# A change to a kernel

A Trainium2 kernel in raw Bass. Each change is traced through the code before it is run; then its result is given, and at the end why.

## The inputs

From the reference program:

~~~python
kernel_name = 'mk_adj_preln_d4_adj_128_38d3dd'
~~~

The reference program's inputs, by name, type and shape:

~~~text
x: float32 [64, 256, 128]
adj: float32 [256, 256]
L0_gnn_b_lin: float32 [256]
L0_gnn_a: float32 [256]
L1_gnn_Wi: float32 [128, 128]
L1_gnn_bi: float32 [128]
L1_gnn_We: float32 [256, 1]
L1_gnn_be: float32 [1]
L1_gnn_Wn: float32 [256, 128]
L1_gnn_bn: float32 [128]
L1_gnn_Wm: float32 [256, 128]
L1_gnn_bm: float32 [128]
L2_gnn_q: float32 [128, 128]
L2_gnn_k: float32 [128, 128]
L2_gnn_v: float32 [128, 128]
L3_gnn_w3_w: float32 [128, 256]
L3_gnn_w3_b: float32 [128]
L3_gnn_u3_w: float32 [128, 128]
L3_gnn_u3_b: float32 [128]
L3_gnn_w4_w: float32 [128, 256]
L3_gnn_w4_b: float32 [128]
L3_gnn_w5_w: float32 [128, 256]
L3_gnn_w5_b: float32 [128]
L3_gnn_u5_w: float32 [128, 128]
L3_gnn_u5_b: float32 [128]
~~~

## The kernel

This version passes the check below. Parts that the changes do not touch are left out, as marked.

~~~python
from contextlib import ExitStack
import concourse.bass as bass
from concourse import mybir
F32 = mybir.dt.float32
ALU = mybir.AluOpType
ACT = mybir.ActivationFunctionType
AXIS = mybir.AxisListType
P = 128
N = 256
NB = N // P
E = 256
EC = E // P
NEG_SLOPE0 = 0.2
# ... lines 14 to 17 left out
GROUPS = 4
ROWS = P // GROUPS
LOTS_B = EC * ROWS
LOTS = 2 * LOTS_B
BLOCKS = GROUPS * NB
RING = 8
ROUNDS = LOTS // RING
LEAD = 3
POST = dict(score=5, exp=6, transpose=10, copy=11, aggregate=12, tanh=14, residual=15)
PRE = dict(stats=40, norm=43, transpose=46, copy=49, project=57, evacuate=61)
# ... lines 28 to 31 left out
LN3 = dict(stats=2, norm=5, transpose=9, copy=10)
L3_AT, L3_PERIOD = 12, 22
L3 = dict(message=0, copy=2, gates=4, reset=7, update=9, candidate=10, z_gate=12, tanh=13, state=15, transpose=18, back=20)
# ... lines 35 to 45 stand in the diff
    for half in (0, LOTS_B):
        put(vector, POST, half, score=7, transpose=1.5, residual=3.4)
# ... lines 48 to 56 stand in the diff
    put(scalar, L2, 0, copy=9.6, tanh=9.6, exp=9.5)
# ... lines 58 to 74 stand in the diff
        for at in (POST["score"], POST["transpose"], PRE["stats"]):
            spare[half + at] += 1
    for at in (LN1["stats"], LN2["stats"], LN3["stats"], L1["elu"], L1["recv_elu"], L2["residual"]):
        spare[at] += 1
    for s in range(STEPS):
# ... lines 80 to 85 stand in the diff
    PAIRS = BATCHES // 2
    x_rows = x.rearrange("b (r p) d -> b p r d", p=P)
    out_rows = out.rearrange("b (r p) d -> b p r d", p=P)
# ... lines 89 to 96 left out
        def at(self, per_turn, more):
            if self.it is None:
                return per_turn * self.m + more
            return self.it * per_turn + (2 * per_turn + more)
    def need(eng, sem, value):
        if isinstance(value, int) and value <= 0:
            return
        eng.wait_ge(sem, value)
# ... lines 105 to 111 left out
    with ExitStack() as ctx:
        def sb(name, shape):
            return ctx.enter_context(nc.sbuf_tensor(name, shape, F32))
        def bank(name):
            return ctx.enter_context(nc.psum_tensor(name, [P, 512], F32))
        def sem(name):
            return ctx.enter_context(nc.semaphore(name))
        ident = sb("ident", [P, P])
# ... lines 120 to 123 left out
        A = sb("A", [P, NB, N])
        AT = sb("AT", [P, NB, N])
        a_col = sb("a_col", [P, EC])
        a_lin = sb("a_lin", [P, EC])
# ... lines 128 to 135 stand in the diff
        Wi = sb("Wi", [P, P])
        We = sb("We", [P, 2])
        be = sb("be", [P, 1])
        We_tgt_wide = sb("We_tgt_wide", [P, P])
        Wn = sb("Wn", [P, 2, P])
        Wm = sb("Wm", [P, 2, P])
        bm_half = sb("bm_half", [1, P])
        cols = sb("cols", [P, 7])
        bias3 = sb("bias3", [P, 3])
        raw2 = sb("raw2", [P, 2, P])
        Wv = sb("Wv", [P, P])
# ... lines 147 to 151 left out
        qT, kT, u3T, u5T_half = (turned[:, n, :] for n in range(4))
        X0 = sb("X0", [P, 2, NB, P])
# ... lines 154 to 160 stand in the diff
        mv0 = sb("mv0", [P, NB, 2])
        var0 = sb("var0", [P, NB])
# ... lines 163 to 187 left out
        h1T = sb("h1T", [P, 2 * N])
        exp1 = sb("exp1", [P, 2 * N])
        xhT = sb("xhT", [P, 2 * N])
        xh = sb("xh", [P, 4, P])
        src_bias = sb("src_bias", [P, 4])
        edge = sb("edge", [P, 2, NB, N])
        aggT = sb("aggT", [P, 2 * N])
        selfT = sb("selfT", [P, 2 * N])
        exp1r = sb("exp1r", [P, 2 * N])
        recvT = sb("recvT", [P, 2 * N])
        h2T = sb("h2T", [P, 2 * N])
        YT = sb("YT", [P, 2 * N])
        HV = sb("HV", [P, 4, P + 1])
# ... lines 201 to 208 left out
        rh = sb("rh", [P, 2 * N])
        cand = sb("cand", [P, 2 * N])
# ... lines 211 to 217 stand in the diff
        gp_const, dve_const, pe_const = sem("gp_const"), sem("dve_const"), sem("pe_const")
# ... lines 219 to 228 stand in the diff
        ln_stats = [sem(f"ln{n}_stats") for n in (1, 2, 3)]
        ln_mv = [sem(f"ln{n}_mv") for n in (1, 2, 3)]
        ln_eps = [sem(f"ln{n}_eps") for n in (1, 2, 3)]
        ln_rstd = [sem(f"ln{n}_rstd") for n in (1, 2, 3)]
        ln_shift = [sem(f"ln{n}_shift") for n in (1, 2, 3)]
        h_ready = [sem(f"h{n}_ready") for n in (1, 2, 3)]
        hT_psum = [sem(f"h{n}T_psum") for n in (1, 2, 3)]
        hT_ready = [sem(f"h{n}T_ready") for n in (1, 2, 3)]
        xh_psum, xh_exp, xh_min, xhT_ready = (sem(n) for n in "xh_psum xh_exp xh_min xhT_ready".split())
        edge_psum, src_ready, xh_ready, edge_tanh, edge_ready = (sem(n) for n in "edge_psum src_ready xh_ready edge_tanh edge_ready".split())
        agg1_psum, aggT_ready, selfT_ready = (sem(n) for n in "agg1_psum aggT_ready selfT_ready".split())
        recv_psum, recv_exp, recv_min, recvT_ready = (sem(n) for n in "recv_psum recv_exp recv_min recvT_ready".split())
        out1_psum, x2_ready = sem("out1_psum"), sem("x2_ready")
        y_psum, yT_ready, hv_ready, logit_psum, tanh2_ready = (sem(n) for n in "y_psum yT_ready hv_ready logit_psum tanh2_ready".split())
        exp2_ready, weight2_ready, agg2_psum, inv2_ready, x3_ready = (sem(n) for n in "exp2_ready weight2_ready agg2_psum inv2_ready x3_ready".split())
        x3_held = sem("x3_held")
        m_psum, mT_ready, r_psum, tr_ready, rh_ready, z_psum, tz_ready = (sem(n) for n in "m_psum mT_ready r_psum tr_ready rh_ready z_psum tz_ready".split())
        cand_psum, cand_ready, diff_ready, gated_ready = (sem(n) for n in "cand_psum cand_ready diff_ready gated_ready".split())
        state_ready, state_psum, state_back = (sem(n) for n in "state_ready state_psum state_back".split())
        out_ready, out_stored = sem("out_ready"), sem("out_stored")
# ... lines 249 to 258 left out
        def _(sp):
            def load(dst, src, done=loaded_rest):
                sp.dma_start(dst, src, allow_slow_non_contiguous=True).then_inc(done, 16)
            sp.sem_inc(out_stored, 16)
# ... lines 263 to 303 left out
        def _(gp):
            gp.memset(ident[:], 0.0).then_inc(gp_const, 1)
# ... lines 306 to 311 stand in the diff
                gp.tensor_tensor(minus_mean_, mean, minus_one[:, 0:width], ALU.mult)
                gp.tensor_tensor(eps_var, var_, eps[:, 0:width], ALU.add).then_inc(sem_eps, 1)
                gp.wait_ge(sem_eps, value)
                gp.tensor_tensor(rstd_, eps_var, minus_half[:, 0:width], ALU.pow).then_inc(sem_rstd, 1)
                gp.wait_ge(sem_rstd, value)
                gp.tensor_tensor(shift_, minus_mean_, rstd_, ALU.mult).then_inc(sem_shift, 1)
            def pre(value):
                norm_factors(mv0[:, :, 0], mv0[:, :, 1], var0[:], rstd0[:], minus_mean0[:], shift0[:], NB,
                             pre_mv, pre_eps, pre_rstd, pre_shift, value)
# ... lines 321 to 330 stand in the diff
                        if t == ln["stats"] and runs:
                            norm(n, turn)
            run_turns(gp, body)
        @block.vector
        def _(dve):
            def constant(ins, step, done=dve_const):
                ins.then_inc(done, 1)
                dve.wait_ge(done, step)
            def setup_layer0():
                constant(dve.memset(a_window[:], 0.0), 2)
                dve.wait_ge(loaded, 16 * LOADS0)
                dve.tensor_scalar(a_window[:, :, ROWS - 1:ROWS], a_col[:].unsqueeze(2), 1.0 - NEG_SLOPE0, None, ALU.mult)
# ... lines 343 to 353 stand in the diff
                    dve.memset(ones[:], 1.0)
                    dve.memset(HV[:, :, P:P + 1], 1.0)
                    dve.tensor_copy(We_tgt_wide[:], We[:, 1:2].to_broadcast([P, P]))
# ... lines 357 to 363 left out
                if t == SETUP_REST["vector_turned"]:
                    dve.wait_ge(pe_rest_const, 1)
                    dve.tensor_copy(turned[:, 0:3], R1[:, 0:3 * P].rearrange("p (n k) -> p n k", n=3))
                    dve.tensor_scalar(turned[:, 3], R1[:, 3 * P:4 * P], 0.5, None, ALU.mult)
                    constant(dve.tensor_copy(W345[:], R0[:, 0:3 * P].rearrange("p (n k) -> p n k", n=3)), 5, dve_rest_const)
                    constant(dve.tensor_tensor(W345[:, 0], W345[:, 0], W345[:, 1], ALU.subtract), DVE_REST_TURNED, dve_rest_const)
# ... lines 370 to 422 stand in the diff
                                                        lin_i[:, y, r:r + 1], ALU.subtract, ALU.add)
                    last.then_inc(exp_bias_ready, 1)
# ... lines 425 to 431 stand in the diff
                    dve.wait_ge(tanh0_ready, value)
                    dve.scalar_tensor_tensor(X1[:, NB * y:NB * y + NB], tanh0[:], 0.5, X0[:, y], ALU.mult,
                                             ALU.add).then_inc(x1_ready, 1)
            def stats(t, ln, n, src, pair):
                if t == ln["stats"]:
# ... lines 437 to 443 stand in the diff
                        last = dve.bn_aggr(mv[:, n, r], st[:, n, r])
                    last.then_inc(ln_mv[n], 1)
# ... lines 446 to 452 stand in the diff
                pair = turn.at(1, 0)
                if t == LN1["stats"]:
# ... lines 455 to 461 stand in the diff
                if t == L1["mask"]:
                    dve.wait_ge(edge_tanh, pair)
                    for y in range(2):
                        last = dve.scalar_tensor_tensor(edge[:, y], edge[:, y], 1.0, maskT[:], ALU.add, ALU.mult)
                    last.then_inc(edge_ready, 1)
                if t == L1["agg_copy"]:
# ... lines 468 to 474 stand in the diff
                                      ALU.add).then_inc(x2_ready, 1)
            def layer2(t, turn):
# ... lines 477 to 480 left out
                if t == L2["mask"]:
                    dve.wait_ge(exp2_ready, pair)
                    dve.tensor_tensor(weight2[:], weight2[:], AT[:].unsqueeze(1).to_broadcast([P, 2, NB, N]),
# ... lines 484 to 497 stand in the diff
            def layer3(t, turn):
                pair = turn.at(1, -1)
                if t == LN3["stats"]:
# ... lines 501 to 505 left out
                for cols_, blocks_, _, gates, step, _ in layer3_parts(turn, s):
                    if p == L3["update"]:
                        dve.wait_ge(tr_ready, step)
                        dve.scalar_tensor_tensor(rh[:, cols_], tr[:, cols_], 1.0, h3T[:, cols_], ALU.add, ALU.mult).then_inc(rh_ready, 1)
# ... lines 510 to 521 stand in the diff
                    if p == L3["back"] and s == STEPS - 1:
                        dve.wait_ge(state_psum, step)
                        dve.wait_ge(out_stored, turn.at(32, -48))
                        dve.tensor_tensor(OUT[:, blocks_], rows(gates[:, cols_]), X3_held[:, blocks_], ALU.add).then_inc(out_ready, 1)
# ... lines 526 to 550 left out
        def _(act):
            def blocks(turn, t):
                y, p = divmod(t, LOTS_B)
                row, c = divmod(p, EC)
                place, rnd = t % RING, t // RING
# ... lines 556 to 566 stand in the diff
                    act.wait_ge(pre_shift, value)
                    for r in range(NB):
                        last = act.activation(H0[:, y, r], X0[:, y, r], ACT.Relu, bias=shift0[:, r:r + 1], scale=rstd0[:, r:r + 1])
                    last.then_inc(h0_ready, 1)
                if p == PRE["copy"]:
# ... lines 572 to 582 stand in the diff
                    for r in range(NB):
                        last = act.activation(prob[:, r], S[y][:, r * N:(r + 1) * N], ACT.Exp, bias=exp_bias[:, r:r + 1],
                                              accum_out=row_sum[:, r:r + 1])
                    last.then_inc(prob_ready, 1)
                if p == POST["copy"]:
                    act.wait_ge(probT_psum, value)
                    act.activation(probT[:], PB[:].rearrange("p (r i) -> p r i", r=NB), ACT.Copy).then_inc(probT_ready, 1)
                if p == POST["tanh"]:
                    act.wait_ge(attn_psum, value)
                    act.wait_ge(half_inv_ready, value)
# ... lines 593 to 601 left out
            def layer1(t, turn):
                pair = turn.at(1, 0)
                norm(t, LN1, 0, X1, h1, pair)
                if t == LN1["copy"]:
                    act.wait_ge(hT_psum[0], pair)
# ... lines 607 to 616 stand in the diff
                        for r in range(NB):
                            n = NB * y + r
                            last = act.activation(edge[:, y, r], S[1][:, y * N:(y + 1) * N], ACT.Tanh,
                                                  bias=src_bias[:, n:n + 1], scale=0.5)
# ... lines 621 to 643 stand in the diff
                if t == L2["exp"]:
                    act.wait_ge(tanh2_ready, pair)
                    act.activation(weight2[:], logit2[:], ACT.Exp, scale=LOGIT_BOUND2).then_inc(exp2_ready, 1)
            def layer3(t, turn):
                pair = turn.at(1, -1)
                norm(t, LN3, 2, X3_held, h3, pair)
                if t == LN3["copy"]:
                    act.wait_ge(hT_psum[2], pair)
                    act.activation(h3T[:], R0[:], ACT.Copy).then_inc(hT_ready[2], 1)
# ... lines 653 to 655 left out
                for cols_, blocks_, messages, gates, step, _ in layer3_parts(turn, s):
                    if p == L3["copy"]:
                        act.wait_ge(m_psum, step)
                        act.activation(mT[:, cols_], messages[:, cols_], ACT.Copy).then_inc(mT_ready, 1)
                    if p == L3["reset"]:
                        act.wait_ge(r_psum, step)
                        act.activation(tr[:, cols_], gates[:, cols_], ACT.Tanh, bias=bias3[:, 1:2], scale=0.5).then_inc(tr_ready, 1)
                    if p == L3["z_gate"]:
                        act.wait_ge(z_psum, step)
                        act.activation(tz[:, cols_], gates[:, cols_], ACT.Tanh, bias=bias3[:, 0:1], scale=0.5).then_inc(tz_ready, 1)
                    if p == L3["tanh"]:
                        act.wait_ge(cand_psum, step)
                        act.activation(cand[:, cols_], messages[:, cols_], ACT.Tanh, bias=bias3[:, 2:3]).then_inc(cand_ready, 1)
                    if p == L3["back"] and s < STEPS - 1:
                        act.wait_ge(state_psum, step)
                        act.activation(h3[:, blocks_], rows(gates[:, cols_]), ACT.Copy).then_inc(state_back, 1)
# ... lines 672 to 692 left out
        def _(pe):
            def mm(dst, lhsT, rhs, start=True, stop=True):
                return pe.matmul(dst, lhsT, rhs, start=start, stop=stop)
            def setup_layer0():
                pe.wait_ge(gp_const, 2)
                pe.wait_ge(loaded, 16 * LOADS0)
                for j in range(NB):
                    for i in range(NB):
# ... lines 701 to 711 stand in the diff
                    pe.wait_ge(loaded_rest, 16 * LOADS_REST)
                    for n, w in enumerate((raw2[:, 0], raw2[:, 1], rawu[:, 0], rawu[:, 1])):
                        pe.transpose(R1[:, n * P:(n + 1) * P], w, ident[:])
# ... lines 715 to 718 left out
                if t == SETUP_REST["product"]:
                    pe.wait_ge(dve_rest_const, DVE_REST_TURNED)
                    mm(R0[:, 0:P], qT, kT).then_inc(pe_rest_const, 1)
                if t == SETUP_REST["ready"]:
                    pe.wait_ge(dve_rest_const, DVE_REST_ALL)
            def lot(turn, t):
                y, p = divmod(t, LOTS_B)
                row, c = divmod(p, EC)
                place, rnd = t % RING, t // RING
                if p == 0:
                    need(pe, prob_ready, turn.at(2, y - 1))
                    if y == 0:
                        need(pe, x3_ready, turn.at(1, -1))
# ... lines 732 to 744 stand in the diff
                last.then_inc(freed[place], 1)
            def pre(p, y, value, bank_read=None):
                if p == PRE["transpose"]:
                    pe.wait_ge(h0_ready, value)
# ... lines 749 to 751 left out
                if p == PRE["project"]:
                    pe.wait_ge(h0T_ready, value)
                    if bank_read is not None:
# ... lines 755 to 764 stand in the diff
                    for j in range(NB):
                        for i in range(NB):
                            last = pe.transpose(PB[:, j * N + i * P:j * N + (i + 1) * P], prob[:, i, j * P:(j + 1) * P], ident[:])
                    last.then_inc(probT_psum, 1)
                if p == POST["aggregate"]:
                    pe.wait_ge(probT_ready, value)
# ... lines 771 to 774 left out
            def turn_blocks(n, bank_):
                for r in range(4):
                    last = pe.transpose(bank_[:, r * P:(r + 1) * P], (h1, h2, h3)[n][:, r], ident[:])
                last.then_inc(hT_psum[n], 1)
            def layer1(t, turn):
                pair = turn.at(1, 0)
                if t == LN1["transpose"]:
                    pe.wait_ge(h_ready[0], pair)
# ... lines 783 to 812 stand in the diff
                        mm(S[1][:, n * P:(n + 1) * P], ones[0:1, :], bm_half[:], True, False)
                        mm(S[1][:, n * P:(n + 1) * P], recvT[:, n * P:(n + 1) * P], Wm[:, 0], False, False)
                        last = mm(S[1][:, n * P:(n + 1) * P], xhT[:, n * P:(n + 1) * P], Wm[:, 1], False, True)
                    last.then_inc(out1_psum, 1)
            def layer2(t, turn):
# ... lines 818 to 842 stand in the diff
                                          HV[:, NB * y + r], r == 0, r == NB - 1)
                    last.then_inc(agg2_psum, 1)
            def layer3(t, turn):
# ... lines 846 to 852 left out
                for cols_, blocks_, messages, gates, step, back in layer3_parts(turn, s):
                    if p == L3["message"]:
                        if s == 0:
                            pe.wait_ge(hT_ready[2], pair)
# ... lines 857 to 862 left out
                    if p == L3["gates"]:
                        pe.wait_ge(mT_ready, step)
                        mm(gates[:, cols_], W345[:, 1], mT[:, cols_], True, False)
                        mm(gates[:, cols_], u3T, h3T[:, cols_], False, True).then_inc(r_psum, 1)
                        mm(messages[:, cols_], W345[:, 2], mT[:, cols_], True, False)
                    if p == L3["candidate"]:
                        pe.wait_ge(tr_ready, step)
                        pe.matmul(gates[:, cols_], W345[:, 0], mT[:, cols_], start=False, stop=True,
                                  skip_group_check=True).then_inc(z_psum, 1)
                        pe.wait_ge(rh_ready, step)
                        mm(messages[:, cols_], u5T_half, rh[:, cols_], False, True).then_inc(cand_psum, 1)
# ... lines 874 to 881 left out
            pe.wait_ge(dve_const, DVE_CONST_ALL)
# ... lines 883 to 907 left out
def kernel(**inputs):
# ... lines 909 to 913 left out
    for name in _INS:
        a = np.ascontiguousarray(inputs[name])
        arrays[f"in_{name}"] = a
        args.append(nc.dram_tensor(f"in_{name}", a.shape, mybir.dt.from_np(a.dtype), kind="ExternalInput").ap())
# ... lines 918 to 921 left out
~~~

## The check

Each version is built for the chip and then run in the instruction-level simulator with its race detector on. The run must end, and the outputs must be finite and agree with the reference within bounds. A version can fail by a data race, a semaphore race, a deadlock, NaN or inf, wrong values, a read of memory that it has not written, or a refusal by the build. The simulator fills memory that was never written with NaN and refuses most reads of bytes that still belong to an earlier tile.

## Change 1, to the kernel above

~~~diff
--- before.py
+++ after.py
@@ -35,11 +35,12 @@
 SRC_COLS = slice(2 * N - 4, 2 * N)
 LOADS0, LOADS_REST = 3, 21
 SETUP_REST = dict(vector_raw=12, transpose=14, vector_turned=20, product=24, vector_product=30, ready=34)
-DVE_CONST_A_LIN, DVE_CONST_ALL = 4, 7
+DVE_CONST_A_LIN, DVE_CONST_ALL = 4, 9
 DVE_REST_TURNED, DVE_REST_ALL = 6, 7
-VECTOR_BLOCK, SCALAR_BLOCK = 2.63, 3.62
+VECTOR_BLOCK, VECTOR_START, SCALAR_BLOCK, POOL_BLOCK = 2.67, 0.69, 3.57, 4.5
+LARGEST = 3.4028234e38
 def stage_costs():
-    vector, scalar = [0.0] * LOTS, [0.0] * LOTS
+    vector, scalar, pool = [0.0] * LOTS, [0.0] * LOTS, [0.0] * LOTS
     def put(costs, table, at, **stages):
         for name, cost in stages.items():
             costs[at + table[name]] += cost
@@ -48,9 +49,11 @@
         put(scalar, POST, half, exp=10, copy=4.8, tanh=5)
         put(vector, PRE, half, stats=5.5, evacuate=0.6)
         put(scalar, PRE, half, norm=5, copy=2.6, evacuate=12)
+        put(pool, PRE, half, stats=20)
     for ln in (LN1, LN2, LN3):
         put(vector, ln, 0, stats=11)
         put(scalar, ln, 0, norm=10, copy=4.8)
+        put(pool, ln, 0, stats=20)
     put(vector, L1, 0, elu=10, edge_copy=1.3, mask=12, agg_copy=6, recv_elu=10, residual=6)
     put(scalar, L1, 0, exp=5.7, edge_copy=4.8, tanh=14.2, agg_copy=4.8, recv_exp=5.7)
     put(vector, L2, 0, mask=11.4, residual=11.8)
@@ -58,17 +61,21 @@
     for s in range(STEPS):
         put(vector, L3, L3_AT + s * L3_PERIOD, update=6, state=18)
         put(scalar, L3, L3_AT + s * L3_PERIOD, copy=4.8, reset=5.7, z_gate=5.7, tanh=5.7, back=4.8 if s < STEPS - 1 else 0)
-    return vector, scalar
+    return vector, scalar, pool
 def share_blocks():
-    vector, scalar = stage_costs()
-    shares, v, s = [], 0.0, 0.0
+    vector, scalar, pool = stage_costs()
+    shares, v, s, q = [], 0.0, 0.0, 0.0
     for t in range(LOTS):
-        n = min(range(1, BLOCKS), key=lambda n: max(v + (BLOCKS - n) * VECTOR_BLOCK, s + n * SCALAR_BLOCK))
-        shares.append(n)
-        v += (BLOCKS - n) * VECTOR_BLOCK + vector[t]
-        s += n * SCALAR_BLOCK + scalar[t]
+        def ends(share):
+            d, g, a = share
+            return sorted((v + VECTOR_START * (1 + d % 2) + d * VECTOR_BLOCK, q + g * POOL_BLOCK, s + a * SCALAR_BLOCK), reverse=True)
+        d, g, a = min(((d, BLOCKS - d - a, a) for d in range(1, BLOCKS) for a in range(1, BLOCKS - d)), key=ends)
+        shares.append((d, g, a))
+        v += VECTOR_START * (1 + d % 2) + d * VECTOR_BLOCK + vector[t]
+        q += g * POOL_BLOCK + pool[t]
+        s += a * SCALAR_BLOCK + scalar[t]
     return shares
-ACT_BLOCKS = share_blocks()
+SHARES = share_blocks()
 def spare_blocks():
     spare = [0] * LOTS
     for half in (0, LOTS_B):
@@ -80,6 +87,29 @@
         spare[L3_AT + s * L3_PERIOD + L3["state"]] += 2
     return spare
 SPARE_BLOCKS = spare_blocks()
+def vector_pieces(t):
+    left, held = SHARES[t][0], []
+    for _ in range(SPARE_BLOCKS[t]):
+        if left >= 2:
+            size = 2 if left >= 4 and left % 2 == 0 else 1
+            held.insert(0, (left - size, left))
+            left -= size
+    first = [(0, left - left % 2)] if left > 1 else []
+    if left % 2:
+        first.append((left - 1, left))
+    return first + held, len(first)
+PIECES = [vector_pieces(t) for t in range(LOTS)]
+def group_half(n):
+    return divmod(n, NB)
+def node(t, n):
+    row = t % LOTS_B // EC
+    g, half = group_half(n)
+    return half * P + g * ROWS + row
+def scalar_runs(y, c, n):
+    mine = [n >= BLOCKS - SHARES[y * LOTS_B + row * EC + c][2] for row in range(ROWS)]
+    edges = [row for row in range(ROWS) if mine[row] and (row == 0 or not mine[row - 1])]
+    ends = [row + 1 for row in range(ROWS) if mine[row] and (row == ROWS - 1 or not mine[row + 1])]
+    return list(zip(edges, ends))
 def gnn_stack(nc, x, adj, L0_b, L0_a, L1_Wi, L1_bi, L1_We, L1_be, L1_Wn, L1_bn, L1_Wm, L1_bm, L2_q, L2_k, L2_v,
               L3_w3_w, L3_w3_b, L3_u3_w, L3_u3_b, L3_w4_w, L3_w4_b, L3_w5_w, L3_w5_b, L3_u5_w, L3_u5_b, out):
     BATCHES = x.shape[0]
@@ -128,8 +158,12 @@
         a_lin_wide = sb("a_lin_wide", [P, EC, P])
         a_window = sb("a_window", [P, EC, 2 * ROWS - 1])
         b0_col = sb("b0_col", [P, EC])
-        w_lin = sb("w_lin", [P, 3])
-        w2_lin_wide = sb("w2_lin_wide", [P, P])
+        AT_minus = sb("AT_minus", [P, N])
+        w_lin = sb("w_lin", [P, 4])
+        w_lin4 = sb("w_lin4", [P, 4])
+        w2_lin = sb("w2_lin", [P, 1])
+        by_max = sb("by_max", [P, EC, 2, NB, P])
+        lin_w = sb("lin_w", [P, 2, NB, P])
         A_bias = sb("A_bias", [P, NB, N])
         maskT = sb("maskT", [P, NB, N])
         maskT_tmp = sb("maskT_tmp", [P, NB, N])
@@ -154,7 +188,7 @@
         H0 = sb("H0", [P, 2, NB, P])
         H0T = sb("H0T", [P, 2, N])
         U = sb("U", [P, 2, EC, N])
-        V = sb("V", [P, 2, EC, N])
+        W = sb("W", [P, 2, EC, N])
         lin_i = sb("lin_i", [P, 2, NB])
         ring = sb("ring", [P, RING, GROUPS, NB * N])
         st0 = sb("st0", [P, NB, 6])
@@ -211,7 +245,7 @@
         diff = sb("diff", [P, 2 * N])
         gated = sb("gated", [P, 2 * N])
         S = [bank("S0"), bank("S1")]
-        V_bank = [bank("V0"), bank("V1")]
+        W_bank = [bank("W0"), bank("W1")]
         PA, PB = bank("PA"), bank("PB")
         R0, R1 = bank("R0"), bank("R1")
         loaded = sem("loaded")
@@ -219,10 +253,12 @@
         loaded_rest, dve_rest_const, pe_rest_const = sem("loaded_rest"), sem("dve_rest_const"), sem("pe_rest_const")
         by_dve = [sem(f"by_dve{n}") for n in range(RING)]
         by_act = [sem(f"by_act{n}") for n in range(RING)]
+        by_pool = [sem(f"by_pool{n}") for n in range(RING)]
+        mask_ones, mask_set, pool_begun = sem("mask_ones"), sem("mask_set"), sem("pool_begun")
         freed = [sem(f"freed{n}") for n in range(RING)]
         x_loaded, pre_stats, pre_mv, pre_eps, pre_rstd = (sem(n) for n in "x_loaded pre_stats pre_mv pre_eps pre_rstd".split())
         pre_shift, h0_ready, h0T_psum, h0T_ready = (sem(n) for n in "pre_shift h0_ready h0T_psum h0T_ready".split())
-        uv_psum, u_ready, v_ready = (sem(n) for n in "uv_psum u_ready v_ready".split())
+        uw_psum, u_ready, w_ready = (sem(n) for n in "uw_psum u_ready w_ready".split())
         max_ready, exp_bias_ready, prob_ready = (sem(n) for n in "max_ready exp_bias_ready prob_ready".split())
         probT_psum, probT_ready, inv_ready, half_inv_ready = (sem(n) for n in "probT_psum probT_ready inv_ready half_inv_ready".split())
         attn_psum, tanh0_ready, x1_ready = (sem(n) for n in "attn_psum tanh0_ready x1_ready".split())
@@ -306,6 +342,15 @@
             gp.wait_ge(gp_const, 1)
             gp.affine_select(out=ident[:], in_=ident[:], compare_op=ALU.not_equal, fill=1.0, base=0,
                              pattern=[[-1, P]], channel_multiplier=1).then_inc(gp_const, 1)
+            gp.memset(by_max[:], 1.0).then_inc(mask_ones, 1)
+            gp.wait_ge(mask_ones, 1)
+            for y in range(2):
+                for c in range(EC):
+                    for n in range(BLOCKS):
+                        g, half = group_half(n)
+                        for first, end in scalar_runs(y, c, n):
+                            last = gp.memset(by_max[:, c, y, half, g * ROWS + first:g * ROWS + end], 0.0)
+            last.then_inc(mask_set, 1)
             gp.wait_ge(dve_const, 1)
             def norm_factors(mean, var_, eps_var, rstd_, minus_mean_, shift_, width, sem_in, sem_eps, sem_rstd, sem_shift, value):
                 gp.wait_ge(sem_in, value)
@@ -321,10 +366,28 @@
             def norm(n, turn):
                 norm_factors(mv[:, n, :, 0], mv[:, n, :, 1], var[:, n], rstd[:, n], minus_mean[:, n], shift[:, n], 4,
                              ln_mv[n], ln_eps[n], ln_rstd[n], ln_shift[n], turn.at(1, -(n // 2)))
+            def blocks(turn, t):
+                y, p = divmod(t, LOTS_B)
+                row, c = divmod(p, EC)
+                place, rnd = t % RING, t // RING
+                d, count, _ = SHARES[t]
+                if p == 0:
+                    gp.wait_ge(u_ready, turn.at(2, y + 1))
+                    gp.wait_ge(w_ready, turn.at(2, y + 1))
+                need(gp, freed[place], turn.at(ROUNDS, rnd))
+                gp.sem_inc(pool_begun, 1)
+                for n in range(d, d + count):
+                    g, half = group_half(n)
+                    i = node(t, n)
+                    last = gp.tensor_scalar(ring[:, place, g, half * N:(half + 1) * N], W[:, y, c], LARGEST,
+                                            U[:, y, c, i:i + 1], ALU.min, ALU.max)
+                last.then_inc(by_pool[place], 1)
             pre(1)
             def body(turn):
                 for t in range(LOTS):
                     y, p = divmod(t, LOTS_B)
+                    if turn.has_main:
+                        blocks(turn, t)
                     if p == PRE["stats"] and turn.has_main and (y == 0 or turn.pre_next):
                         pre(turn.at(2, y + 2))
                     for n, (ln, runs) in enumerate(((LN1, turn.has_l12), (LN2, turn.has_l12), (LN3, turn.has_l3))):
@@ -343,11 +406,19 @@
                 constant(dve.tensor_scalar(a_lin[:], a_col[:], NEG_SLOPE0, None, ALU.mult), 3)
                 constant(dve.tensor_copy(a_lin_wide[:], a_lin[:].unsqueeze(2).to_broadcast([P, EC, P])), DVE_CONST_A_LIN)
                 dve.wait_ge(pe_const, 1)
+                dve.tensor_scalar(AT_minus[:], R0[:, N:2 * N], -1.0, None, ALU.mult)
                 constant(dve.tensor_copy(AT[:], R0[:].rearrange("p (r i) -> p r i", r=NB)), 5)
                 dve.wait_ge(pe_const, 2)
-                constant(dve.tensor_copy(w_lin[:], R1[:, 0:3]), 6)
-                dve.tensor_copy(w2_lin_wide[:], w_lin[:, 1:2].to_broadcast([P, P]))
-                constant(dve.tensor_scalar(A_bias[:], A[:], w_lin[:, 2:3], None, ALU.add), DVE_CONST_ALL)
+                constant(dve.tensor_copy(w_lin[:], R1[:, 0:4]), 6)
+                dve.tensor_tensor(w2_lin[:], w_lin[:, 1:2], w_lin[:, 2:3], ALU.add)
+                constant(dve.tensor_scalar(w_lin4[:], w_lin[:], (1.0 - NEG_SLOPE0) / NEG_SLOPE0, None, ALU.mult), 7)
+                dve.tensor_scalar(A_bias[:], A[:], w_lin[:, 3:4], None, ALU.add)
+                dve.wait_ge(mask_set, 1)
+                wide = lin_w[:].rearrange("p y r i -> p (y r i)")
+                constant(dve.scalar_tensor_tensor(wide, by_max[:, 0].rearrange("p y r i -> p (y r i)"), w_lin4[:, 1:2],
+                                                  w2_lin[:].to_broadcast([P, 2 * NB * P]), ALU.mult, ALU.add), 8)
+                constant(dve.scalar_tensor_tensor(wide, by_max[:, 1].rearrange("p y r i -> p (y r i)"), w_lin4[:, 2:3],
+                                                  wide, ALU.mult, ALU.add), DVE_CONST_ALL)
             def setup_rest(t):
                 if t == SETUP_REST["vector_raw"]:
                     dve.wait_ge(loaded_rest, 16 * LOADS_REST)
@@ -370,53 +441,62 @@
                 if t == SETUP_REST["vector_product"]:
                     dve.wait_ge(pe_rest_const, 2)
                     constant(dve.tensor_copy(G[:], R0[:, 0:P]), DVE_REST_ALL, dve_rest_const)
-            lot = dict(blocks=0, done=0)
+            lot = dict(pieces=[], done=0)
             def start_lot(turn, t):
-                lot.update(turn=turn, t=t, blocks=BLOCKS - ACT_BLOCKS[t], done=0)
+                pieces, at_once = PIECES[t]
+                lot.update(turn=turn, t=t, pieces=pieces, done=0)
                 need(dve, freed[t % RING], turn.at(ROUNDS, t // RING))
                 if t % LOTS_B == 0:
-                    y = t // LOTS_B
-                    dve.wait_ge(u_ready, turn.at(2, y + 1))
-                    dve.wait_ge(v_ready, turn.at(2, y + 1))
-                while lot["done"] < max(1, lot["blocks"] - SPARE_BLOCKS[t]):
-                    one_block()
-            def one_block():
-                if lot["done"] == lot["blocks"]:
+                    dve.wait_ge(w_ready, turn.at(2, t // LOTS_B + 1))
+                while lot["done"] < at_once:
+                    one_piece()
+            def one_piece():
+                if lot["done"] == len(lot["pieces"]):
                     return
-                y, p = divmod(lot["t"], LOTS_B)
+                t = lot["t"]
+                y, p = divmod(t, LOTS_B)
                 row, c = divmod(p, EC)
-                place = lot["t"] % RING
-                g, half = divmod(lot["done"], NB)
-                i = half * P + g * ROWS + row
-                block_ = dve.tensor_scalar(ring[:, place, g, half * N:(half + 1) * N], V[:, y, c],
-                                           U[:, y, c, i:i + 1], 0.0, ALU.add, ALU.max)
+                place = t % RING
+                first, end = lot["pieces"][lot["done"]]
+                g, half = group_half(first)
+                w = W_bank[y][:, c * N:(c + 1) * N]
+                if end - first == 1:
+                    i = node(t, first)
+                    piece = dve.tensor_tensor(ring[:, place, g, half * N:(half + 1) * N],
+                                              U[:, y, c, i:i + 1].to_broadcast([P, N]), w, ALU.max)
+                else:
+                    groups = (end - first) // NB
+                    u = U[:, y, c].rearrange("p (h g w) -> p g h w", h=NB, g=GROUPS)[:, g:g + groups, :, row]
+                    piece = dve.tensor_tensor(ring[:, place, g:g + groups].rearrange("p g (h j) -> p g h j", h=NB),
+                                              u.unsqueeze(3).to_broadcast([P, groups, NB, N]),
+                                              w.unsqueeze(1).unsqueeze(1).to_broadcast([P, groups, NB, N]), ALU.max)
                 lot["done"] += 1
-                if lot["done"] == lot["blocks"]:
-                    block_.then_inc(by_dve[place], 1)
+                if lot["done"] == len(lot["pieces"]):
+                    piece.then_inc(by_dve[place], 1)
             def finish_lot():
-                while lot["done"] < lot["blocks"]:
-                    one_block()
+                while lot["done"] < len(lot["pieces"]):
+                    one_piece()
             def pre(p, y, value):
                 if p == PRE["stats"]:
                     dve.wait_ge(x_loaded, value * 16)
                     for r in range(NB):
                         last = dve.bn_stats(st0[:, r], X0[:, y, r])
                     last.then_inc(pre_stats, 1)
-                    one_block()
+                    one_piece()
                     dve.wait_ge(pre_stats, value)
                     dve.memset(wait_carrier[:], 0.0)
                     for r in range(NB):
                         last = dve.bn_aggr(mv0[:, r], st0[:, r])
                     last.then_inc(pre_mv, 1)
                 if p == PRE["evacuate"]:
-                    dve.wait_ge(uv_psum, value)
+                    dve.wait_ge(uw_psum, value)
                     dve.tensor_copy(lin_i[:, y], PA[:, N:N + NB])
             def post(p, y, value, lots_done):
                 if p == POST["score"]:
                     dve.wait_ge(freed[RING - 1], lots_done)
                     dve.tensor_reduce(neg_max[:], S[y][:].rearrange("p (r j) -> p r j", r=NB), AXIS.X, ALU.max,
                                       negate=True).then_inc(max_ready, 1)
-                    one_block()
+                    one_piece()
                     dve.wait_ge(max_ready, value)
                     for r in range(NB):
                         last = dve.scalar_tensor_tensor(exp_bias[:, r:r + 1], neg_max[:, r:r + 1], lin_i[:, y, r:r + 1],
@@ -425,7 +505,7 @@
                 if p == POST["transpose"]:
                     dve.wait_ge(prob_ready, value)
                     dve.reciprocal(inv_sum[:], row_sum[:]).then_inc(inv_ready, 1)
-                    one_block()
+                    one_piece()
                     dve.wait_ge(inv_ready, value)
                     dve.tensor_scalar(half_inv[:], inv_sum[:], 0.5, None, ALU.mult).then_inc(half_inv_ready, 1)
                 if p == POST["residual"]:
@@ -437,7 +517,7 @@
                     for r in range(4):
                         last = dve.bn_stats(st[:, n, r], src[:, r])
                     last.then_inc(ln_stats[n], 1)
-                    one_block()
+                    one_piece()
                     dve.wait_ge(ln_stats[n], pair)
                     dve.memset(wait_carrier[:], 0.0)
                     for r in range(4):
@@ -446,7 +526,7 @@
             def elu(bank_, bias, exp_, dst, sem_exp, sem_min, sem_out, turn):
                 dve.wait_ge(sem_exp, turn.at(1, 0))
                 dve.tensor_scalar(exp_[:], exp_[:], 1.0, 1.0, ALU.min, ALU.subtract).then_inc(sem_min, 1)
-                one_block()
+                one_piece()
                 dve.wait_ge(sem_min, turn.at(1, 0))
                 dve.scalar_tensor_tensor(dst[:], bank_[:], bias, exp_[:], ALU.add, ALU.max).then_inc(sem_out, 1)
             def layer1(t, turn):
@@ -455,7 +535,7 @@
                     dve.wait_ge(x1_ready, turn.at(2, 0))
                 stats(t, LN1, 0, X1, pair)
                 if t == L1["elu"]:
-                    elu(V_bank[1], cols[:, 0:1], exp1, xhT, xh_exp, xh_min, xhT_ready, turn)
+                    elu(W_bank[1], cols[:, 0:1], exp1, xhT, xh_exp, xh_min, xhT_ready, turn)
                 if t == L1["edge_copy"]:
                     dve.wait_ge(edge_psum, pair)
                     dve.tensor_scalar(src_bias[:], PA[:, SRC_COLS], be[:], 0.5, ALU.add, ALU.mult).then_inc(src_ready, 1)
@@ -468,7 +548,7 @@
                     dve.wait_ge(agg1_psum, pair)
                     dve.tensor_tensor(selfT[:], xhT[:], S[1][:], ALU.mult).then_inc(selfT_ready, 1)
                 if t == L1["recv_elu"]:
-                    elu(V_bank[1], cols[:, 1:2], exp1r, recvT, recv_exp, recv_min, recvT_ready, turn)
+                    elu(W_bank[1], cols[:, 1:2], exp1r, recvT, recv_exp, recv_min, recvT_ready, turn)
                 if t == L1["residual"]:
                     dve.wait_ge(out1_psum, pair)
                     dve.tensor_tensor(X2[:], S[1][:].rearrange("p (r d) -> p r d", r=4), X1[:],
@@ -484,14 +564,14 @@
                                       ALU.mult).then_inc(weight2_ready, 1)
                 if t == L2["residual"]:
                     dve.wait_ge(agg2_psum, pair)
-                    for y, bank_ in enumerate((S[0], V_bank[0])):
+                    for y, bank_ in enumerate((S[0], W_bank[0])):
                         sums = bank_[:, 0:NB * (P + 1)].rearrange("p (r d) -> p r d", r=NB)
                         last = dve.reciprocal(inv2[:, NB * y:NB * y + NB], sums[:, :, P])
                     last.then_inc(inv2_ready, 1)
-                    one_block()
+                    one_piece()
                     dve.wait_ge(inv2_ready, pair)
                     for n in range(4):
-                        bank_, r = (S[0], V_bank[0])[n // NB], n % NB
+                        bank_, r = (S[0], W_bank[0])[n // NB], n % NB
                         last = dve.scalar_tensor_tensor(X3[:, n], bank_[:, r * (P + 1):r * (P + 1) + P], inv2[:, n:n + 1],
                                                         X2[:, n], ALU.mult, ALU.add)
                     last.then_inc(x3_ready, 1)
@@ -510,12 +590,12 @@
                     if p == L3["state"]:
                         dve.wait_ge(cand_ready, step)
                         dve.tensor_tensor(diff[:, cols_], cand[:, cols_], h3T[:, cols_], ALU.subtract).then_inc(diff_ready, 1)
-                        one_block()
+                        one_piece()
                         dve.wait_ge(diff_ready, step)
                         dve.wait_ge(tz_ready, step)
                         dve.scalar_tensor_tensor(gated[:, cols_], tz[:, cols_], 1.0, diff[:, cols_], ALU.add,
                                                  ALU.mult).then_inc(gated_ready, 1)
-                        one_block()
+                        one_piece()
                         dve.wait_ge(gated_ready, step)
                         dve.scalar_tensor_tensor(h3T[:, cols_], gated[:, cols_], 0.5, h3T[:, cols_], ALU.mult,
                                                  ALU.add).then_inc(state_ready, 1)
@@ -556,11 +636,12 @@
                 need(act, freed[place], turn.at(ROUNDS, rnd))
                 if p == 0:
                     act.wait_ge(u_ready, turn.at(2, y + 1))
-                for n in range(BLOCKS - ACT_BLOCKS[t], BLOCKS):
-                    g, half = divmod(n, NB)
-                    i = half * P + g * ROWS + row
-                    last = act.activation(ring[:, place, g, half * N:(half + 1) * N], V_bank[y][:, c * N:(c + 1) * N], ACT.Relu,
-                                          bias=U[:, y, c, i:i + 1])
+                    act.wait_ge(w_ready, turn.at(2, y + 1))
+                for n in range(BLOCKS - SHARES[t][2], BLOCKS):
+                    g, half = group_half(n)
+                    i = node(t, n)
+                    last = act.activation(ring[:, place, g, half * N:(half + 1) * N], W[:, y, c], ACT.Relu,
+                                          bias=U[:, y, c, i:i + 1], scale=-1.0)
                 last.then_inc(by_act[place], 1)
             def pre(p, y, value):
                 if p == PRE["norm"]:
@@ -572,11 +653,11 @@
                     act.wait_ge(h0T_psum, value)
                     act.activation(H0T[:, y], PA[:, 0:N], ACT.Copy).then_inc(h0T_ready, 1)
                 if p == PRE["evacuate"]:
-                    act.wait_ge(uv_psum, value)
+                    act.wait_ge(uw_psum, value)
                     for c in range(EC):
                         last = act.activation(U[:, y, c], PB[:, c * N:(c + 1) * N], ACT.Identity, bias=b0_col[:, c:c + 1])
                     last.then_inc(u_ready, 1)
-                    act.activation(V[:, y], V_bank[y][:].rearrange("p (c n) -> p c n", c=EC), ACT.Copy).then_inc(v_ready, 1)
+                    act.activation(W[:, y], W_bank[y][:].rearrange("p (c n) -> p c n", c=EC), ACT.Copy).then_inc(w_ready, 1)
             def post(p, y, value):
                 if p == POST["exp"]:
                     act.wait_ge(exp_bias_ready, value)
@@ -607,10 +688,10 @@
                     act.activation(h1T[:], S[1][:], ACT.Copy).then_inc(hT_ready[0], 1)
                 if t == L1["exp"]:
                     act.wait_ge(xh_psum, pair)
-                    act.activation(exp1[:], V_bank[1][:], ACT.Exp, bias=cols[:, 0:1]).then_inc(xh_exp, 1)
+                    act.activation(exp1[:], W_bank[1][:], ACT.Exp, bias=cols[:, 0:1]).then_inc(xh_exp, 1)
                 if t == L1["edge_copy"]:
                     act.wait_ge(edge_psum, pair)
-                    act.activation(xh[:], V_bank[1][:].rearrange("p (r d) -> p r d", r=4), ACT.Copy).then_inc(xh_ready, 1)
+                    act.activation(xh[:], W_bank[1][:].rearrange("p (r d) -> p r d", r=4), ACT.Copy).then_inc(xh_ready, 1)
                 if t == L1["tanh"]:
                     act.wait_ge(src_ready, pair)
                     for y in range(2):
@@ -621,23 +702,23 @@
                     last.then_inc(edge_tanh, 1)
                 if t == L1["agg_copy"]:
                     act.wait_ge(agg1_psum, pair)
-                    act.activation(aggT[:], V_bank[1][:], ACT.Copy).then_inc(aggT_ready, 1)
+                    act.activation(aggT[:], W_bank[1][:], ACT.Copy).then_inc(aggT_ready, 1)
                 if t == L1["recv_exp"]:
                     act.wait_ge(recv_psum, pair)
-                    act.activation(exp1r[:], V_bank[1][:], ACT.Exp, bias=cols[:, 1:2]).then_inc(recv_exp, 1)
+                    act.activation(exp1r[:], W_bank[1][:], ACT.Exp, bias=cols[:, 1:2]).then_inc(recv_exp, 1)
             def layer2(t, turn):
                 pair = turn.at(1, 0)
                 norm(t, LN2, 1, X2, h2, pair)
                 if t == LN2["copy"]:
                     act.wait_ge(hT_psum[1], pair)
-                    act.activation(h2T[:], V_bank[0][:], ACT.Copy).then_inc(hT_ready[1], 1)
+                    act.activation(h2T[:], W_bank[0][:], ACT.Copy).then_inc(hT_ready[1], 1)
                 if t == L2["copy"]:
                     act.wait_ge(y_psum, pair)
                     act.activation(YT[:], S[0][:], ACT.Copy).then_inc(yT_ready, 1)
-                    act.activation(HV[:, :, 0:P], V_bank[0][:].rearrange("p (r d) -> p r d", r=4), ACT.Copy).then_inc(hv_ready, 1)
+                    act.activation(HV[:, :, 0:P], W_bank[0][:].rearrange("p (r d) -> p r d", r=4), ACT.Copy).then_inc(hv_ready, 1)
                 if t == L2["tanh"]:
                     act.wait_ge(logit_psum, pair)
-                    for y, bank_ in enumerate((S[0], V_bank[0])):
+                    for y, bank_ in enumerate((S[0], W_bank[0])):
                         last = act.activation(logit2[:, y], bank_[:].rearrange("p (r n) -> p r n", r=NB), ACT.Tanh,
                                               scale=float(P) ** -0.5 / LOGIT_BOUND2)
                     last.then_inc(tanh2_ready, 1)
@@ -701,11 +782,12 @@
                         last = pe.transpose(R0[:, j * N + i * P:j * N + (i + 1) * P], A[:, i, j * P:(j + 1) * P], ident[:])
                 last.then_inc(pe_const, 1)
                 pe.wait_ge(dve_const, DVE_CONST_A_LIN)
-                for j in range(2):
-                    for c in range(EC):
-                        mm(R1[:, j:j + 1], A[:, c, j * P:(j + 1) * P], a_lin[:, c:c + 1], c == 0, c == EC - 1)
                 for c in range(EC):
-                    last = mm(R1[:, 2:3], a_lin_wide[:, c], b0_col[:, c:c + 1], c == 0, c == EC - 1)
+                    mm(R1[:, 0:1], A[:, c, 0:P], a_lin[:, c:c + 1], c == 0, c == EC - 1)
+                for c in range(EC):
+                    mm(R1[:, 1 + c:2 + c], A[:, c, P:2 * P], a_lin[:, c:c + 1])
+                for c in range(EC):
+                    last = mm(R1[:, 3:4], a_lin_wide[:, c], b0_col[:, c:c + 1], c == 0, c == EC - 1)
                 last.then_inc(pe_const, 1)
             def setup_rest(t):
                 if t == SETUP_REST["transpose"]:
@@ -732,13 +814,14 @@
                     elif turn.has_l12:
                         pe.wait_ge(x2_ready, turn.at(1, 0))
                     pe.wait_ge(h0T_ready, turn.at(2, y + 1))
-                    pe.matmul(S[y][:].rearrange("p (r j) -> p r j", r=NB), w2_lin_wide[:],
-                              H0T[:, y].unsqueeze(1).to_broadcast([P, NB, N]), start=True, stop=False,
-                              skip_group_check=True)
+                    for r in range(NB):
+                        pe.matmul(S[y][:, r * N:(r + 1) * N], lin_w[:, y, r], H0T[:, y], start=r == 0, stop=False,
+                                  skip_group_check=True)
                     pe.matmul(S[y][:].rearrange("p (r j) -> p r j", r=NB), ident[:], A_bias[:], start=False, stop=False,
                               skip_group_check=True)
                 pe.wait_ge(by_dve[place], turn.at(ROUNDS, rnd + 1))
                 pe.wait_ge(by_act[place], turn.at(ROUNDS, rnd + 1))
+                pe.wait_ge(by_pool[place], turn.at(ROUNDS, rnd + 1))
                 for g in range(GROUPS):
                     last = pe.matmul(S[y][g * ROWS:(g + 1) * ROWS, :], a_window[:, c, ROWS - 1 - row:2 * ROWS - 1 - row],
                                      ring[:, place, g], start=False, stop=p == LOTS_B - 1, skip_group_check=True)
@@ -755,10 +838,10 @@
                         pe.wait_ge(*bank_read)
                     for r in range(NB):
                         mm(PA[:, N + r:N + r + 1], H0T[:, y, r * P:(r + 1) * P], w_lin[:, 0:1])
-                    for j, bank_ in enumerate((PB, V_bank[y])):
+                    for j, bank_ in enumerate((PB, W_bank[y])):
                         for c in range(EC):
-                            last = mm(bank_[:, c * N:(c + 1) * N], AT[:, j, c * P:(c + 1) * P], H0T[:, y])
-                    last.then_inc(uv_psum, 1)
+                            last = mm(bank_[:, c * N:(c + 1) * N], (AT[:, 0], AT_minus)[j][:, c * P:(c + 1) * P], H0T[:, y])
+                    last.then_inc(uw_psum, 1)
             def post(p, y, value):
                 if p == POST["transpose"]:
                     pe.wait_ge(prob_ready, value)
@@ -783,30 +866,30 @@
                     turn_blocks(0, S[1])
                 if t == L1["project"]:
                     pe.wait_ge(hT_ready[0], pair)
-                    mm(V_bank[1][:], Wi[:], h1T[:]).then_inc(xh_psum, 1)
+                    mm(W_bank[1][:], Wi[:], h1T[:]).then_inc(xh_psum, 1)
                 if t == L1["edge_terms"]:
                     pe.wait_ge(xhT_ready, pair)
                     mm(S[1][:], We_tgt_wide[:], xhT[:])
                     for n in range(4):
                         mm(PA[:, SRC_COLS.start + n:SRC_COLS.start + n + 1], xhT[:, n * P:(n + 1) * P], We[:, 0:1])
                     for n in range(4):
-                        last = pe.transpose(V_bank[1][:, n * P:(n + 1) * P], xhT[:, n * P:(n + 1) * P], ident[:])
+                        last = pe.transpose(W_bank[1][:, n * P:(n + 1) * P], xhT[:, n * P:(n + 1) * P], ident[:])
                     last.then_inc(edge_psum, 1)
                 if t == L1["aggregate"]:
                     pe.wait_ge(xh_ready, pair)
                     pe.wait_ge(edge_ready, pair)
                     for y in range(2):
                         for r in range(NB):
-                            mm(V_bank[1][:, y * N:(y + 1) * N], xh[:, NB * y + r], edge[:, y, r], r == 0, r == NB - 1)
+                            mm(W_bank[1][:, y * N:(y + 1) * N], xh[:, NB * y + r], edge[:, y, r], r == 0, r == NB - 1)
                     for y in range(2):
                         for r in range(NB):
                             last = mm(S[1][:, y * N:(y + 1) * N], ones[:], edge[:, y, r], r == 0, r == NB - 1)
                     last.then_inc(agg1_psum, 1)
                 if t == L1["receive"]:
                     pe.wait_ge(aggT_ready, pair)
-                    mm(V_bank[1][:], Wn[:, 0], aggT[:], True, False)
+                    mm(W_bank[1][:], Wn[:, 0], aggT[:], True, False)
                     pe.wait_ge(selfT_ready, pair)
-                    mm(V_bank[1][:], Wn[:, 1], selfT[:], False, True).then_inc(recv_psum, 1)
+                    mm(W_bank[1][:], Wn[:, 1], selfT[:], False, True).then_inc(recv_psum, 1)
                 if t == L1["out"]:
                     pe.wait_ge(recvT_ready, pair)
                     for n in range(4):
@@ -818,25 +901,25 @@
                 pair = turn.at(1, 0)
                 if t == LN2["transpose"]:
                     pe.wait_ge(h_ready[1], pair)
-                    turn_blocks(1, V_bank[0])
+                    turn_blocks(1, W_bank[0])
                 if t == L2["project"]:
                     pe.wait_ge(hT_ready[1], pair)
                     pe.wait_ge(prob_ready, turn.at(2, 1 if turn.has_main else 0))
                     mm(S[0][:], G[:], h2T[:])
                     for n in range(4):
-                        last = mm(V_bank[0][:, n * P:(n + 1) * P], h2T[:, n * P:(n + 1) * P], Wv[:])
+                        last = mm(W_bank[0][:, n * P:(n + 1) * P], h2T[:, n * P:(n + 1) * P], Wv[:])
                     last.then_inc(y_psum, 1)
                 if t == L2["scores"]:
                     pe.wait_ge(yT_ready, pair)
                     pe.wait_ge(hv_ready, pair)
-                    for y, bank_ in enumerate((S[0], V_bank[0])):
+                    for y, bank_ in enumerate((S[0], W_bank[0])):
                         for r in range(NB):
                             n = NB * y + r
                             last = mm(bank_[:, r * N:(r + 1) * N], h2T[:, n * P:(n + 1) * P], YT[:, y * N:(y + 1) * N])
                     last.then_inc(logit_psum, 1)
                 if t == L2["aggregate"]:
                     pe.wait_ge(weight2_ready, pair)
-                    for y, bank_ in enumerate((S[0], V_bank[0])):
+                    for y, bank_ in enumerate((S[0], W_bank[0])):
                         for i in range(NB):
                             for r in range(NB):
                                 last = mm(bank_[:, i * (P + 1):(i + 1) * (P + 1)], weight2[:, y, r, i * P:(i + 1) * P],
~~~

### Trace

1. The hunks in order.
- Constants: `DVE_CONST_ALL` 7 to 9; new vector, scalar and pool costs; `LARGEST`.
- `share_blocks` returns `(d, g, a)` per lot; `vector_pieces`, `group_half`, `node`, `scalar_runs` are new.
- SBUF: adds `AT_minus`, `w_lin4`, `w2_lin`, `by_max`, `lin_w`; drops `w2_lin_wide`; `w_lin` is 4 wide; `V` becomes `W`.
- PSUM: `V_bank` becomes `W_bank`.
- Semaphores: `by_pool` x8, `mask_ones`, `mask_set`, `pool_begun`; `uw_psum` and `w_ready` are renames.
- GpSimd: mask memsets, `blocks`.
- Vector: setup of `AT_minus`, `w_lin4`, `lin_w`; lots become pieces reading `W_bank[y]` in PSUM.
- Scalar: Relu reads SBUF `W` with `scale=-1.0`.
- PE: R1 columns 0 to 3, two `lin_w` matmuls into `S[y]`, a `by_pool` wait, `AT_minus` as weights.

2. Do the shares cover all 8 blocks? `d` runs 1..7, `a` runs 1..7-d, and the middle is 8-d-a, so at least 1. Vector takes 0..d-1, GpSimd d..d+g-1 = 7-a, scalar from 8-a to 7. Every `last` is bound and each engine increments once per lot.

3. Pieces. With d=4 and spare 1: size 2, held (2,4), left 2, first [(0,2)]. With d=3 and spare 2: held (2,3), then left 2 gives size 1, held (1,2), left 1, first [(0,1)]. With d=3 and spare 0: [(0,2),(2,3)]. Every piece wider than 1 starts even and has even length, so `groups = (end - first)//NB` is exact. `at_once` is at least 1. The increment fires at `done == len(pieces)`, and `finish_lot` reaches it.

4. Wide-piece operands. `ring[:, place, g:g+groups]` is [P, groups, 2, 256]. `u` is `U` viewed as h=2, g=4, w=32, fixed at `row`, giving element h*128+g*32+row, which equals `node`. Free dims are (32, groups), (128, 2), (0, 256): three beyond the partition. The Trainium skill, on SBUF, describes an operand as a start address plus step/count pairs with a separate channel count, and its scalar-operand page names three 3-D patterns for tensor_tensor. Three free dims fit if the partition is counted apart. The `weight2` multiply has the same written rank, though its dims merge. `w` is the only PSUM input, so the rule of at most one PSUM tensor input holds.

5. The algebra. relu(u+v) = max(u,-v)+v. `AT_minus = -R0[:, N:2N]` is the negated j=1 half, so `W` = -v. Scalar: Relu(-W+U) = relu(u+v). GpSimd: max(min(W, LARGEST), U) = max(u,-v). Vector: the same. For non-scalar blocks, (1-s)·a_c·v_c is missing from the score. `w_lin[1+c]` = A_c^T·(s·a_c); times (1-s)/s = 4 gives the missing vector. `w2_lin` is columns 1+2, the full linear part.

6. Mask indexing. `scalar_runs` uses lot `y*64 + row*2 + c`, agreeing with `divmod(p, EC)`. `by_max[:, c, y, half, g*32+row]` is zero for scalar blocks. `lin_w[:, y, r]` has column g*32+row for r=half. The window matmul puts the row at partition g*32+row, with half in columns half*N. They agree. n=7 always yields a run, so `last` exists. Memsets to 0 follow the 1.0 fill after `gp.wait_ge(mask_ones, 1)`.

7. The constant chain: a_window 2, a_lin 3, a_lin_wide 4, AT 5, w_lin 6, w_lin4 7, lin_w 8 and 9. `w2_lin` precedes `w_lin4` on the in-order Vector queue, and step 7 is awaited before its use. The second `lin_w` pass reads `wide` after step 8. `w_lin4[:,1:2]` pairs with c=0, `[:,2:3]` with c=1. `A_bias` takes column 3, where PE now puts the b0 product. `pe.wait_ge(dve_const, DVE_CONST_ALL)` covers lin_w, AT_minus and A_bias.

8. R1 columns: can start=True of one erase another? PSUM rules say only bits are cleared, not data. Columns 0 and 3 finish their two-matmul sums with no other start between. No loss.

9. `S[y]` start: r=0 has start=True and clears the whole bank's bits, r=1 has start=False on clear bits and overwrites, then A_bias adds on both. Correct.

10. Setup deadlock? Vector waits `mask_set`; GpSimd reaches it after only its own `gp_const` and `mask_ones`, before `gp.wait_ge(dve_const, 1)`. No cycle.

11. Vector no longer waits `u_ready`. ScalarE issues U's two activations, then the W copy; the queue is strict FIFO and `w_ready` fires on completion of the later one. The kernel's `last.then_inc` loops rely on the same in-order completion. Ordered. The wait value is 2*turn+y+1 at t=0 and t=64.

12. Does Vector now collide in `W_bank[y]`? In half 0 it reads bank 0 (lots 0..63), in half 1 bank 1. `W_bank[1]` is rewritten by the projection at t=57 and evacuated at 61; `W_bank[0]` at t=121 and 125. The evacuation ends before `w_ready`. Scalar now uses SBUF `W` for Relu, so two engines do not read one bank in the lots. Layer 1 uses bank 1, layer 2 bank 0. The L1 and L2 tables are left out, but before the change Relu read the same bank over the same lots, and PE passed `by_act` as it now passes `by_dve` before later work. So Vector's read span is no wider than the old one.

13. Overwrite of `U[:, y]` and `W[:, y]`: ScalarE writes after `uw_psum`; PE's projection follows its waits on `by_dve`, `by_act` and the added `by_pool` for that y's lots (lot 63 before t=121; lot 127 before the next turn's t=57). GpSimd's last read is thus closed.

14. Ring: `need(gp, freed[place], turn.at(16, rnd))`. Turn 0, t=0: 0, skipped; t=8: 1; t=127: 15; turn 1, t=0: 16. PE waits 16*turn+rnd+1 on `by_pool`. Matching.

15. GpSimd ordering deadlock: at t=40 it does blocks(40), needing lot 32 freed, then pre, needing Vector's stats at t=40, which has the same freed requirement. Scalar's norm comes at 43. GpSimd is held no further back than Vector. `pool_begun` has no waiter, so no wait can race with it.

16. Legality: GpSimd touches only SBUF (`W`, `U`, `ring`, masks). `LARGEST` is finite in fp32. Space grows by 4096+2048+1024-512 bytes plus a few; the full sum cannot be formed, but the printed buffers, a 64 KiB ring included, suggest room. Eleven more semaphores leave the count below the 256 on the core, of which some are reserved.

17. Weighing: no fault follows from the printed lines. The riskiest new access is Vector's direct read of `W_bank[y]`, closed by `dve.wait_ge(w_ready, ...)` before and PE's `by_dve` wait after. The remaining doubt is the three-free-dim broadcast operand and the hidden tables. The forecast is a pass.

Verdict before the run: it passes the check (chance of passing: 86 in 100).

### Result

The version passed the check. It also gave the right result on a Trainium2 chip.

## Why change 1 passed

A near version failed with a data race:

~~~text
RaceCondition: Single-core race (core 0)
READ(by_max) without proper synchronization with prior op WRITE(by_max) which is Pool instruction #9, but this READ is only synchronized with Pool instructions through #8.
Prior Instruction I-160 :  PL Memset wait:S[mask_ones]>=1 out=[dt.float32@by_max_set+169:[[1024, 128], [1, 1]]] mode=Const constant=0 
[cut]
~~~

From that version to this one:

~~~diff
--- before.py
+++ after.py
@@ -350,6 +350,6 @@
                         g, half = group_half(n)
                         for first, end in scalar_runs(y, c, n):
-                            gp.memset(by_max[:, c, y, half, g * ROWS + first:g * ROWS + end], 0.0)
-            gp.sem_inc(mask_set, 1)
+                            last = gp.memset(by_max[:, c, y, half, g * ROWS + first:g * ROWS + end], 0.0)
+            last.then_inc(mask_set, 1)
             gp.wait_ge(dve_const, 1)
             def norm_factors(mean, var_, eps_var, rstd_, minus_mean_, shift_, width, sem_in, sem_eps, sem_rstd, sem_shift, value):
@@ -448,5 +448,5 @@
                 need(dve, freed[t % RING], turn.at(ROUNDS, t // RING))
                 if t % LOTS_B == 0:
-                    dve.wait_ge(u_ready, turn.at(2, t // LOTS_B + 1))
+                    dve.wait_ge(w_ready, turn.at(2, t // LOTS_B + 1))
                 while lot["done"] < at_once:
                     one_piece()
@@ -637,8 +637,9 @@
                 if p == 0:
                     act.wait_ge(u_ready, turn.at(2, y + 1))
+                    act.wait_ge(w_ready, turn.at(2, y + 1))
                 for n in range(BLOCKS - SHARES[t][2], BLOCKS):
                     g, half = group_half(n)
                     i = node(t, n)
-                    last = act.activation(ring[:, place, g, half * N:(half + 1) * N], W_bank[y][:, c * N:(c + 1) * N], ACT.Relu,
+                    last = act.activation(ring[:, place, g, half * N:(half + 1) * N], W[:, y, c], ACT.Relu,
                                           bias=U[:, y, c, i:i + 1], scale=-1.0)
                 last.then_inc(by_act[place], 1)
~~~

The easiest place to break is the hand-over of `by_max` from GpSimd to Vector. GpSimd fills it with 1.0, then writes zero runs with many memsets. Vector reads `by_max[:, 0]` and `by_max[:, 1]` to form `lin_w`, guarded only by `dve.wait_ge(mask_set, 1)`. That wait helps only if the increment means that the zero writes have landed. The passing version keeps the last memset in `last` and ends with `last.then_inc(mask_set, 1)`.

The near version ended with `gp.sem_inc(mask_set, 1)`. Its message names a READ of `by_max` not ordered after Pool instruction #9, a zero memset that waits `S[mask_ones]>=1`, with Pool synchronized only through #8. The READ is not printed; it is likely the first `scalar_tensor_tensor` into `wide`.

The rule comes from a skill page and the message fits it. The Trainium skill, on PSUM, says that a semaphore increment executed by the sequencer waits only for earlier instructions to be dispatched, while one attached to an engine instruction fires on its completion. Each zero memset spans all 128 partitions, and each Q7 core starts the next instruction after its share of the previous one, so the last memset's completion covers the earlier ones.

The trace in hindsight. The forecast was right, but the line that mattered was hardly tested. Step 10 took `mask_set` only as a deadlock question, and step 6 checked the mask's indices and its order after `mask_ones`. Neither asked whether the increment marks completion of the zero memsets. Step 17 named Vector's read of `W_bank[y]` as the riskiest access; its ordering was closed by steps 11 and 12, and no printed run fails there. The operand with three free dims, open in step 17, was accepted by the build and gave right results on the chip. Step 12 rested partly on the left-out L1 and L2 tables, and step 16 guessed at room in SBUF; the pass settles that the buffers fit.

To carry over. When a change adds buffer writes on GpSimd that another engine reads, check that the semaphore increment is attached to the last writing instruction with `then_inc` rather than issued as a separate `sem_inc` after it with neither a covering wait nor an explicit drain on GpSimd between.
